# A change to a kernel

A Trainium2 kernel in Tile. Each change is traced through the code before it is run; then its result is given, and at the end why.

## The inputs

From the reference program:

~~~python
kernel_name = 'mk_adj_resnorm_d1_adj_512_9267eb'
def setup_inputs(seed: int = 0):
    np.random.seed(seed)
    _w = jnp.asarray
    def _rec_inputs():
        import jax
        import jax.numpy as jnp
        _gk = jax.random.key(seed)
        x = -0.0002928 + 1 * jax.random.normal(jax.random.fold_in(_gk, 1), (16, 1024, 512), jnp.float32)
        _w = (1.0 + jnp.arange(1024, dtype=jnp.float32)) ** -0.5
        _w = _w / _w.mean()
        _pij = jnp.clip(0.00390625 * _w[:, None] * _w[None, :], 0.0, 1.0)
        _a = jax.random.uniform(jax.random.fold_in(_gk, 2), (1024, 1024)) < _pij
        _af = _a.astype(jnp.float32)
        adj = _af
        return x, adj
    x, adj = _rec_inputs()
    def _L0_gnn_setup():
        import jax, jax.numpy as jnp
        import numpy as np
        B, N, D, H = (4, 2048, 512, 8)
        HD = D // H
        key = jax.random.key(seed)
        ks = jax.random.split(key, 10)
        x = jax.random.normal(ks[0], (B, N, D), dtype=jnp.float32)
        adj = (jax.random.uniform(ks[1], (N, N)) < 0.1).astype(jnp.float32)
        s = 1.0 / np.sqrt(D)
        Wq = jax.random.normal(ks[2], (D, D), dtype=jnp.float32) * s
        Wk = jax.random.normal(ks[3], (D, D), dtype=jnp.float32) * s
        Wv = jax.random.normal(ks[4], (D, D), dtype=jnp.float32) * s
        Wo = jax.random.normal(ks[5], (D, D), dtype=jnp.float32) * s
        bq = jnp.zeros((D,), jnp.float32)
        bk = jnp.zeros((D,), jnp.float32)
        bv = jnp.zeros((D,), jnp.float32)
        bo = jnp.zeros((D,), jnp.float32)
        return {'x': x, 'adj': adj, 'Wq': Wq, 'bq': bq, 'Wk': Wk, 'bk': bk, 'Wv': Wv, 'bv': bv, 'Wo': Wo, 'bo': bo}
    _L0_gnn_all = _L0_gnn_setup()
    _L0_gnn_in = {k: v for k, v in _L0_gnn_all.items() if k in ('Wq', 'bq', 'Wk', 'bk', 'Wv', 'bv', 'Wo', 'bo', )}
    del _L0_gnn_all
    return {
        "x": x,
        "adj": adj,
        "L0_gnn_Wq": _L0_gnn_in["Wq"],
        "L0_gnn_bq": _L0_gnn_in["bq"],
        "L0_gnn_Wk": _L0_gnn_in["Wk"],
        "L0_gnn_bk": _L0_gnn_in["bk"],
        "L0_gnn_Wv": _L0_gnn_in["Wv"],
        "L0_gnn_bv": _L0_gnn_in["bv"],
        "L0_gnn_Wo": _L0_gnn_in["Wo"],
        "L0_gnn_bo": _L0_gnn_in["bo"],
    }
~~~

## The kernel

This version passes the check below. Parts that the changes do not touch are left out, as marked.

~~~python
from contextlib import ExitStack
import concourse.bass as bass
import concourse.tile as tile
from concourse import mybir
from concourse.bass import ds, ts
from concourse.bass_types import dram_disjoint_views
from concourse.masks import make_identity
from concourse._compat import with_exitstack
F32 = mybir.dt.float32
BF16 = mybir.dt.bfloat16
I32 = mybir.dt.int32
AF = mybir.ActivationFunctionType
OP = mybir.AluOpType
AX = mybir.AxisListType
HEADS = 8
EPS = 1e-5
NEG = 1e9
LIMIT = 31.0
RANGE = 1e-25, 1e25
OWN = (1, 2, 2, 3, 4, 5, 5, 7)
BLOCKS = (0, 0, 0, 0, 0, 0, 1, 5)
DEGREE = (8, 8, 8, 8, 8, 8, 16, 80)
AHEAD = 8
KG_BUFS, Q_BUFS, PV_BUFS, Y_BUFS = 8, 7, 5, 5
NO_ROW = 65536.0
LAZY = 2
SPILL = range(102, 112)
SORTED_AT = range(-13, 0)
AHEAD_LAST = 9
ROWS = 3
EARLY = 13
FIRST = 11
LEAD_IN = 34
SEGMENT = 64
EDGES_FROM = (-17, -16, -15, -14, -13, -12, -11, -18)
PRODUCT = 0.86
SUM = 0.87
TRANSPOSE = 0.44
LEAD_SHARE = 3.45
LISTS_SHARE = 5.4
LAST_SHARE = 3.0
P = 128
def tile_general(tc, ident, W, wq, wk, wv, bias_qk, bo_bc, x, adj, out):
    nc = tc.nc
    B, N, D = x.shape
    HD = D // HEADS
    NPAIR = D // P
    NT = N // P
    HALF = N // 2
    scale = 1.0 / HD ** 0.5
    with tc.tile_pool(name="gwork", bufs=1) as work, tc.tile_pool(name="gsmall", bufs=2) as small, \
            tc.tile_pool(name="gpsum", bufs=1, space=bass.MemoryType.PSUM) as psum:
        W = dict(W)
        for name, w in (("q", wq), ("k", wk), ("v", wv)):
            W[name] = work.tile([P, NPAIR, D], F32, name=f"g_w{name}")
            nc.sync.dma_start(W[name], w.rearrange("(c p) e -> p c e", p=P))
        neg_half = work.tile([P, 1], F32, name="g_neg_half")
        nc.gpsimd.memset(neg_half, -0.5)
        with tc.For_i(0, B, 1) as b:
            xs = work.tile([P, NT, D], F32, name="g_x")
            nc.sync.dma_start(xs, x[ds(b, 1), :, :].rearrange("o (t p) d -> p (o t) d", p=P))
            xT = work.tile([P, NPAIR, N], F32, name="g_xT")
            for c in range(NPAIR):
                p = psum.tile([P, 2, HALF], F32, tag="g_big", name=f"g_pxT_{c}", bufs=3)
# ... lines 65 to 67 left out
            v = work.tile([P, NT, D], F32, name="g_v")
            for t in range(NT):
                p = psum.tile([P, 2, HALF], F32, tag="g_big", name=f"g_pv_{t}", bufs=3)
# ... lines 71 to 73 left out
            oT = work.tile([P, NPAIR, N], F32, name="g_oT")
            for hp in range(NPAIR):
                qk = []
                for i, name in enumerate("qk"):
                    p = psum.tile([P, 2, HALF], F32, tag="g_big", name=f"g_p{name}_{hp}", bufs=3)
# ... lines 79 to 84 left out
                    s = work.tile([P, N], F32, tag=f"g_{name}T", name=f"g_{name}T_{hp}")
                    k = i * NPAIR + hp
                    nc.vector.tensor_scalar(
                        s, p.rearrange("p a n -> p (a n)"), bias_qk[:, k:k + 1], scale if i == 0 else 1.0,
                        op0=OP.add, op1=OP.mult,
                    )
                    qk.append(s)
                q, k = qk
                for qt in range(NT):
                    m = work.tile([P, N], F32, tag="g_m", name=f"g_m_{hp}_{qt}", bufs=2)
                    nc.sync.dma_start(m, adj[ds(qt * P, P), :])
                    nc.gpsimd.tensor_scalar(m, m, -1.0, NEG, op0=OP.add, op1=OP.mult)
                    av = psum.tile([P, P], F32, tag="g_av", name=f"g_av_{hp}_{qt}")
                    for h in range(2):
                        sc = psum.tile([P, 2, HALF], F32, tag="g_big", name=f"g_sc_{hp}_{qt}_{h}", bufs=3)
                        for n in range(2):
                            nc.tensor.matmul(
                                sc[:, n, :], q[ts(h, HD), ts(qt, P)], k[ts(h, HD), ts(n, HALF)], start=True, stop=True
                            )
                        e = work.tile([P, N], F32, tag="g_e", name=f"g_e_{hp}_{qt}_{h}", bufs=2)
                        st = small.tile([P, 3], F32, name="g_st")
# ... lines 106 to 112 left out
                        pt = psum.tile([P, 2, HALF], F32, tag="g_big", name=f"g_pt_{hp}_{qt}_{h}", bufs=3)
                        for t in range(NT):
                            nc.tensor.transpose(pt[:, t // 4, ts(t % 4, P)], e[:, ts(t, P)], ident)
                        eT = work.tile([P, NT, P], F32, tag="g_eT", name=f"g_eT_{hp}_{qt}_{h}", bufs=2)
                        nc.scalar.copy(eT.rearrange("p t q -> p (t q)"), pt.rearrange("p a n -> p (a n)"))
                        for t in range(NT):
                            nc.tensor.matmul(
# ... lines 120 to 123 left out
            for t in range(NT):
                p = psum.tile([P, 2, HALF], F32, tag="g_big", name=f"g_po_{t}", bufs=3)
# ... lines 126 to 130 left out
                stats = small.tile([P, nc.vector.BN_STATS_DIM], F32, name="g_stats")
                mv = small.tile([P, nc.vector.BN_AGGR_DIM], F32, name="g_mv")
                nc.vector.bn_stats(stats, y)
                nc.vector.bn_aggr(mv, stats)
                rstd = small.tile([P, 1], F32, name="g_rstd")
                nc.vector.tensor_scalar(rstd, mv[:, 1:2], EPS, None, op0=OP.add)
                nc.gpsimd.tensor_tensor(rstd, rstd, neg_half, op=OP.pow)
                nc.vector.tensor_scalar(y, y, mv[:, 0:1], rstd, op0=OP.subtract, op1=OP.mult)
            nc.sync.dma_start(out[ds(b, 1), :, :].rearrange("o (t p) d -> p (o t) d", p=P), xs)
@with_exitstack
# ... lines 141 to 154 left out
):
    nc = tc.nc
    B, N, D = x.shape
    HD = D // HEADS
    NPAIR = D // P
    NT = N // P
    HALF = N // 2
    HD2 = D // 2
    scale = 1.0 / HD ** 0.5
    assert N == 1024 and D == 512 and HD == 64 and max(BLOCKS) <= NT
    NS = sum(BLOCKS)
    NB = NS + sum(OWN)
    first = [sum(BLOCKS[:t]) for t in range(NT)]
    own = [sum(OWN[:t]) for t in range(NT)]
    const = ctx.enter_context(tc.tile_pool(name="const", bufs=1))
    ident = const.tile([P, P], F32, name="ident")
    make_identity(nc, ident)
    W = {}
    for name in "qo":
        W[name] = const.tile([P, NPAIR, D], F32, name=f"w{name}")
    bias_qk = const.tile([P, 2 * NPAIR], F32, name="bias_qk")
    bo_bc = const.tile([P, D], F32, name="bo_bc")
    flag = const.tile([1, 1], I32, name="flag")
    def broadcast(t, v):
        nc.scalar.dma_start(t, bass.AP(tensor=v.tensor, offset=v.offset, ap=[[0, P], [1, D]]))
    def load_w(t, w):
        nc.scalar.dma_start(t, w.rearrange("(c p) e -> p c e", p=P))
    with ExitStack() as main:
        one = main.enter_context(tc.tile_pool(name="one", bufs=1))
        work = main.enter_context(tc.tile_pool(name="work", bufs=1))
        small = main.enter_context(tc.tile_pool(name="small", bufs=4))
        psum = main.enter_context(tc.tile_pool(name="psum", bufs=1, space=bass.MemoryType.PSUM))
        dram = main.enter_context(tc.tile_pool(name="dram", bufs=1, space=bass.MemoryType.DRAM))
        def fill_psum(name):
            return psum.tile([P, HALF], F32, tag="fill", name=name, bufs=3)
        neg_half = one.tile([P, 1], F32, name="neg_half")
        nc.gpsimd.memset(neg_half, -0.5)
        neg_one = one.tile([P, 1], F32, name="neg_one")
        nc.gpsimd.memset(neg_one, -1.0)
        mean = one.tile([P, 1], F32, name="mean")
        nc.gpsimd.memset(mean, 1.0 / N)
        place = one.tile([P, N], F32, name="place")
        nc.gpsimd.iota(place, pattern=[[1, N]], base=1, channel_multiplier=0, allow_small_or_imprecise_dtypes=True)
        placed = one.tile([P, max(BLOCKS)], F32, name="placed")
        nc.gpsimd.iota(placed, pattern=[[P, max(BLOCKS)]], base=1, channel_multiplier=1, allow_small_or_imprecise_dtypes=True)
        query = one.tile([P, NT], F32, name="query")
        nc.gpsimd.iota(query, pattern=[[P, NT]], base=0, channel_multiplier=1, allow_small_or_imprecise_dtypes=True)
        before = one.tile([P, P], F32, name="before")
        bq_bc = one.tile([P, D], F32, name="bq_bc")
        bk_norm = one.tile([P, 1], F32, name="bk_norm")
        B11, B21, B22, T1, T2, T3, T4 = (
            work.tile([P, 2, D], F32, tag=name, name=name, bufs=1) for name in ("b11", "b21", "b22", "t1", "t2", "t3", "t4")
        )
        B12 = [None]
        A11, A12, A21, A22 = (W["q"][:, ts(i, 2), ts(j, HD2)] for i in range(2) for j in range(2))
        U2, U3, U4 = (one.tile([P, 2, HD2], F32, name=name) for name in ("u2", "u3", "u4"))
        U1, mixed = A12, [False]
        sums = one.tile([P, NS, P], F32, name="sums")
        key_row = one.tile([P, NB], I32, name="key_row")
        query_row = one.tile([P, NS], I32, name="query_row")
        absent = one.tile([P, NB - NS], F32, name="absent")
        check = one.tile([P, 2 * NT + 2], F32, name="check")
        lone = one.tile([P, 1], F32, name="lone")
        lone_norm = one.tile([P, B], F32, name="lone_norm")
        ends = one.tile([P, 2, B], F32, name="ends")
        asked, ranked = (one.tile([P, NT, 2], F32, name=name) for name in ("asked", "ranked"))
        key, rank = (one.tile([P, NT], F32, name=name) for name in ("key", "rank"))
        rank_row, asked_row = (one.tile([P, NT], I32, name=name) for name in ("rank_row", "asked_row"))
        ADJ = []
        gmax = one.tile([P, B], F32, name="gmax")
        kv_rows = [dram.tile([N + 1, 2 * D], F32, name=f"kv_rows_{i}") for i in range(ROWS)]
        q_rows = [dram.tile([N, D], F32, name=f"q_rows_{i}") for i in range(ROWS)]
        order = dram.tile([N, 2], F32, name="order")
# ... lines 228 to 230 left out
        spill = [dram.tile([P, D], F32, name=f"spill_{i}") for i in range(len(SPILL))]
        residual = [dram.tile([P, D], F32, name=f"residual_{i}") for i in range(B * NT - SPILL[0])]
        zero = work.tile([1, D], F32, tag="q", name="zero", bufs=3)
        nc.gpsimd.memset(zero, 0.0)
        ROWS_OF = {}
        def loads():
            load_w(W["q"], wq)
            broadcast(bq_bc, bq)
            yield
            B12[0] = work.tile([P, 2, D], F32, tag="kv", name="b12", bufs=4)
            load_w(B11, wk[0:HD2, :])
            load_w(B21, wk[HD2:D, :])
            load_w(B12[0], wv[0:HD2, :])
            load_w(B22, wv[HD2:D, :])
            for _ in range(3):
                yield
            load_w(W["o"], wo)
            for i in range(ROWS):
                nc.scalar.dma_start(kv_rows[i][N:N + 1, 0:D], zero)
            nc.vector.tensor_scalar(before, place[:, 0:P], -1.0, query[:, 0:1], op0=OP.add, op1=OP.is_gt)
            yield
            nc.vector.tensor_tensor(T1, B12[0], B11, op=OP.subtract)
            yield
            nc.vector.tensor_tensor(T2, B22, T1, op=OP.subtract)
            yield
            nc.vector.tensor_tensor(T3, B22, B12[0], op=OP.subtract)
            nc.vector.tensor_tensor(T4, B21, T2, op=OP.subtract)
            yield
            nc.vector.tensor_tensor(U3, A22, A12, op=OP.subtract)
            nc.vector.tensor_tensor(U1, A12, A11, op=OP.subtract)
            yield
            nc.vector.tensor_tensor(U2, A22, U1, op=OP.subtract)
            nc.vector.tensor_tensor(U4, A21, U2, op=OP.subtract)
            nc.vector.tensor_tensor(bq_bc[:, HD2:], bq_bc[:, HD2:], bq_bc[:, 0:HD2], op=OP.subtract)
            mixed[0] = True
            yield
            broadcast(bo_bc, bo)
            for name, k in (("bias_rows", 2 * NPAIR), ("bv_rows", NPAIR)):
                ROWS_OF[name] = work.tile([k, D], F32, tag="y", name=name, bufs=Y_BUFS)[:, 0:P]
# ... lines 270 to 273 left out
        def bias_setup():
            bk_bc = work.tile([P, D], F32, tag="y", name="bk_bc", bufs=Y_BUFS)
            broadcast(bk_bc, bk)
            yield
            n4 = small.tile([P, NPAIR], F32, name="bk_norms", bufs=1)
# ... lines 279 to 288 left out
            bv_col = one.tile([P, NPAIR], F32, name="bv_col")
            nc.vector.tensor_copy(bv_col, pb[:, 2 * NPAIR:3 * NPAIR])
            bvb = work.tile([P, NPAIR, P], F32, tag="y", name="bvb", bufs=Y_BUFS)
# ... lines 292 to 300 left out
        def later(k, fn):
            plan.setdefault(now[0] + k, []).append(fn)
        def later_last(k, fn):
            rest.setdefault(now[0] + k, []).append(fn)
        def ranks():
            yield
            for t in range(NT):
                ADJ.append(work.tile([P, N], F32, tag="kvg", name=f"adj_{t}", bufs=KG_BUFS))
                nc.gpsimd.dma_start(ADJ[t], adj[ds(t * P, P), :])
            zeros = small.tile([P, 2 * NT], F32, name="order_first", bufs=1)
# ... lines 311 to 320 left out
            keys = work.tile([P, N], F32, tag="kv", name="keys", bufs=4)
# ... lines 322 to 324 left out
            for t in range(NT):
                nc.tensor.matmul(pk[t // 4][:, ts(t % 4, P)], keys[:, ts(t, P)], ident, start=True, stop=True)
            row = work.tile([P, N], F32, tag="kv", name="key_of", bufs=4)
            for i in range(2):
                nc.scalar.copy(row[:, ts(i, HALF)], pk[i])
            yield
            def scatter(t):
                nc.gpsimd.indirect_dma_start(
                    out=order_views[t], out_offset=bass.IndirectOffsetOnAxis(ap=rank_row[:, t:t + 1], axis=0),
                    in_=asked[:, t, :], in_offset=None,
                )
# ... lines 336 to 354 left out
        def checks():
            for t in range(NT):
                a = ADJ[t]
                nc.scalar.activation(a, a, AF.Square, bias=neg_one, scale=2.0)
                nc.scalar.activation(a, a, AF.Square, bias=neg_one, accum_out=check[:, t:t + 1])
                yield
                nc.gpsimd.memset(a, 0.0)
        listed = set()
        def edges(t):
            nb, J, K = BLOCKS[t], DEGREE[t], OWN[t]
            v = work.tile([P, N], F32, tag="kvg", name=f"codes_{t}", bufs=KG_BUFS)
# ... lines 366 to 371 left out
            st = small.tile([P, 4], F32, name="est")
            deg, end, lim, off = (st[:, i:i + 1] for i in range(4))
            kl = small.tile([P, J + 2], F32, tag=f"kl{J}", name=f"kl_{t}", bufs=2 if J == 8 else 1)
            yield
            if J > SEGMENT:
                assert J <= N // SEGMENT * 16 <= D
                found = work.tile([P, D], F32, tag="o", name=f"found_{t}", bufs=2)[:, 0:N // SEGMENT * 16]
                for i in range(N // SEGMENT):
# ... lines 380 to 386 left out
            for r in range(J // 8):
                nc.vector.max(out=kl[:, ts(r, 8)], in_=v)
                if r < J // 8 - 1:
                    nc.vector.scalar_tensor_tensor(
                        v, v, kl[:, r * 8 + 7:r * 8 + 8], v, op0=OP.is_lt, op1=OP.mult
                    )
                    if J <= SEGMENT or r % 3 == 2:
                        yield
            if J > SEGMENT:
                nc.vector.tensor_scalar(found[:, 0:J], kl[:, 0:J], 0.0, None, op0=OP.is_gt)
                nc.vector.tensor_reduce(st[:, 0:1], found[:, 0:J], axis=AX.X, op=OP.add)
                nc.vector.tensor_tensor(check[:, 2 * NT + 1:], ranked[:, t, 1:2], st[:, 0:1], op=OP.subtract)
            kr = small.tile([P, max(OWN)], F32, tag="kr", name=f"kr_{t}", bufs=2)
            nc.vector.tensor_scalar(off, kl[:, 0:1], 0.0, N + 1.0, op0=OP.is_le, op1=OP.mult)
# ... lines 401 to 410 left out
            if not nb:
                nc.vector.tensor_copy(check[:, NT + t:NT + t + 1], deg)
                listed.add(t)
                return
            yield
            po = fill_psum(f"poff_{t}")
            nc.tensor.matmul(po[:, 0:1], before, deg, start=True, stop=True)
            yield
            nc.vector.tensor_copy(off, po[:, 0:1])
# ... lines 420 to 426 left out
            of = work.tile([P, nb * P], F32, tag=f"of{nb}", name=f"of_{t}", bufs=1)
# ... lines 428 to 431 left out
            step = min(nb, HALF // (J + 2))
            assert step * J <= D
            for i0 in range(0, nb, step):
                n = min(step, nb - i0)
                g0 = first[t] + i0
                pg = fill_psum(f"pe_{t}_{i0}")
                g = pg[:, 0:n * (J + 2)].rearrange("p (n j) -> p n j", n=n)
                for i in range(n):
                    nc.tensor.matmul(g[:, i, :], of[:, ts(i0 + i, P)], kl, start=True, stop=True)
                yield
                e = small.tile([P, 2, n], F32, tag=f"ee{n}", name=f"ee_{t}_{i0}", bufs=2)
                m = work.tile([P, D], F32, tag="qk", name=f"em_{t}_{i0}", bufs=2)[:, 0:n * J].rearrange("p (n j) -> p n j", n=n)
                nc.vector.tensor_tensor(e[:, 0, :], placed[:, i0:i0 + n], g[:, :, J], op=OP.subtract)
                nc.vector.tensor_tensor(
                    m, place[:, None, 0:J].to_broadcast([P, n, J]), e[:, 0, :, None].to_broadcast([P, n, J]),
# ... lines 447 to 454 left out
            for i0 in range(0, nb, 4):
# ... lines 456 to 459 left out
                yield
                nc.scalar.copy(
                    sums[:, first[t] + i0:first[t] + i0 + n, :], pt[:, 0:n * P].rearrange("p (n q) -> p n q", n=n)
                )
            listed.add(t)
        X, XT, SX, KV, VSUM, NRM, Y, OT, PS = {}, {}, {}, {}, {}, {}, {}, {}, {}
        set_up = {}
        def load_x(b, t):
            if b < B:
                X[b, t] = work.tile([P, D], F32, tag="x", name=f"x_{b}_{t}", bufs=3)
                nc.sync.dma_start(X[b, t], x[b, ds(t * P, P), :])
        def transpose_x(b, t):
            def pe():
                xs = X.pop((b, t))
                p = fill_psum(f"pxT_{b}_{t}")
                for c in range(NPAIR):
                    nc.tensor.transpose(p[:, ts(c, P)], xs[:, ts(c, P)], ident)
                def out():
                    XT[b, t] = work.tile([P, D], F32, tag="xT", name=f"xT_{b}_{t}", bufs=4)
                    nc.scalar.copy(XT[b, t], p)
                    n = b * NT + t + 3
                    load_x(n // NT, n % NT)
                    if t % 2 and (b, t) != (0, 1):
                        later(1, combine)
                def combine():
                    if (b, t) != (0, 3) and last_s.get((b * NT + t) // 2 - 1) is None:
                        later(1, combine)
                        return
                    s = [work.tile([P, HD2], F32, tag=f"s{i}", name=f"s{i}_{b}_{t}", bufs=1 + i // 4) for i in (1, 2, 3, 4)]
                    x0, x1 = XT[b, t - 1], XT[b, t]
                    nc.vector.tensor_tensor(s[0], x1[:, 0:HD2], x1[:, HD2:D], op=OP.add)
                    nc.vector.tensor_tensor(s[2], x0[:, 0:HD2], x1[:, 0:HD2], op=OP.subtract)
                    nc.vector.tensor_tensor(s[1], s[0], x0[:, 0:HD2], op=OP.subtract)
                    nc.vector.tensor_tensor(s[3], x0[:, HD2:D], s[1], op=OP.subtract)
                    SX[b, t // 2] = s
                later(1, out)
            return [(TRANSPOSE, pe, None)]
        def q_psum(name):
            return psum.tile([P, HALF], F32, tag="xq", name=name, bufs=1)
        q_done, last_s = {}, {}
        def product(name, lhs, w, out):
            def unit(c):
                if c == 0:
                    PS[name] = q_psum(name) if name == "pq_0_0" else fill_psum(name)
                p = PS[name]
                nc.tensor.matmul(p, lhs()[:, ts(c, P)], w[:, c, :], start=(c == 0), stop=(c == NPAIR - 1))
                if c == NPAIR - 1:
                    del PS[name]
                    later(1, lambda: out(p))
            return [(PRODUCT, lambda c=c: unit(c), None) for c in range(NPAIR)]
        def squares(name, s, sums, scale=1.0):
            sq = work.tile([P, D], F32, tag="ysq", name=f"sq_{name}", bufs=1)
            for h in range(NPAIR):
                nc.scalar.activation(sq[:, ts(h, P)], s[:, ts(h, P)], AF.Square, scale=scale, accum_out=sums[:, h:h + 1])
        def norm(b, t, k):
            if b not in NRM:
                NRM[b] = work.tile([P, NT, NPAIR], F32, tag="nrm", name=f"nrm_{b}", bufs=2)
            squares(f"k_{b}_{t}", k, NRM[b][:, t, :])
        def pair(b, j):
            tt = 2 * j, 2 * j + 1
            R = {}
            def new_kv(i):
                KV[b, tt[i]] = work.tile([P, 2 * D], F32, tag="kv", name=f"kv_{b}_{tt[i]}", bufs=4)
                return KV[b, tt[i]]
            def out_q(i, p):
                assert gathered[0] >= NB * (b - ROWS + 1)
                assert not mixed[0]
                q = work.tile([P, D], F32, tag="q", name=f"q_{b}_{tt[i]}", bufs=3)
                nc.vector.tensor_tensor(q, p, bq_bc, op=OP.add)
                later(1, lambda: nc.sync.dma_start(q_rows[b % ROWS][ds(tt[i] * P, P), :], q))
                q_done[b, j] = True
            def out_k(i, p):
                kv = new_kv(i)
                nc.scalar.copy(kv[:, 0:D], p)
                later_last(1, lambda: norm(b, tt[i], kv[:, 0:D]))
            def out_v(i, p):
                nc.scalar.copy(KV[b, tt[i]][:, D:], p)
                send(i)
            def send(i):
                kv = KV[b, tt[i]]
                later(1, lambda: nc.sync.dma_start(kv_rows[b % ROWS][ds(tt[i] * P, P), :], kv))
                R["sent"] = R.get("sent", 0) + 1
                if R["sent"] == 2:
                    later(1, add_v)
                    if j == NT // 2 - 1:
                        later(2, lambda: urgent.append(mean_pe))
            def add_v():
                kv = [KV.pop((b, t))[:, D:] for t in tt]
                if j == 0:
                    VSUM[b] = work.tile([P, D], F32, tag="vsum", name=f"vsum_{b}", bufs=1)
                    nc.vector.tensor_tensor(VSUM[b], kv[0], kv[1], op=OP.add)
                else:
                    for v in kv:
                        nc.vector.tensor_tensor(VSUM[b], VSUM[b], v, op=OP.add)
            def mean_pe():
                p = fill_psum(f"pm_{b}")
                nc.tensor.matmul(p[0:1, :], mean, VSUM.pop(b), start=True, stop=True)
                def out():
                    m = work.tile([1, D], F32, tag="q", name=f"mean_{b}", bufs=3)
                    nc.scalar.copy(m, p[0:1, :])
                    nc.sync.dma_start(kv_rows[b % ROWS][N:N + 1, D:], m)
                    set_up[b] = True
                    nc.vector.tensor_reduce(gmax[:, b:b + 1], NRM.pop(b), axis=AX.XY, op=OP.max)
                later(1, out)
            def lhs(i):
                return lambda: XT[b, tt[i]]
            n = b * NT + 2 * j + 2
            xt = [u for t in (n, n + 1) if t < B * NT for u in transpose_x(t // NT, t % NT)]
            if (b, j) == (0, 0):
                q0, q1 = (product(f"pq_{b}_{tt[i]}", lhs(i), W["q"], lambda p, i=i: out_q(i, p)) for i in range(2))
                def plain(i, name, top, bottom, out):
                    def unit(c):
                        if c == 0:
                            PS[name] = fill_psum(name)
                        w = top() if c < 2 else bottom
                        nc.tensor.matmul(PS[name], XT[b, tt[i]][:, ts(c, P)], w[:, c % 2, :], start=(c == 0), stop=(c == 3))
                        if c == 3:
                            p = PS.pop(name)
                            later(1, lambda: out(i, p))
                    return [(PRODUCT, lambda c=c: unit(c), None) for c in range(NPAIR)]
                units = q0 + q1 + xt
                for i in range(2):
                    units += plain(i, f"pk_{i}", lambda: B11, B21, out_k)
                for i in range(2):
                    units += plain(i, f"pv_{i}", lambda: B12[0], B22, out_v)
                return units
            def a(i, h):
                return XT[b, tt[i]][:, ts(h, HD2)]
            def unit(bank, left, right, first, after, need):
                def pe():
                    if first:
                        R[bank] = fill_psum(f"p{bank}_{b}_{j}") if bank[0] == "p" else psum.tile(
                            [P, HALF], F32, tag=bank, name=f"{bank}_{b}_{j}", bufs=1
                        )
                    l = left()
                    for c in range(2):
                        nc.tensor.matmul(
                            R[bank], l[:, ts(c, P)], right[:, c, :], start=(first and c == 0), stop=(c == 1),
                            skip_group_check=True,
                        )
                    later(1, after)
                return [(2 * PRODUCT, pe, lambda: (need is None or need in R) and (b, j) in SX)]
            def temp(name):
                R[name] = work.tile([P, D], F32, tag=name, name=f"{name}_{b}_{j}", bufs=1)
                return R[name]
            def out_e():
                nc.scalar.copy(temp("e"), R["x"])
            def out_w():
                nc.vector.tensor_tensor(temp("w"), R["p6"], R["e"], op=OP.add)
            def out_g():
                nc.vector.tensor_tensor(temp("g"), R["p7"], R["w"], op=OP.add)
            def out_k1():
                kv = KV[b, tt[1]]
                nc.vector.tensor_tensor(kv[:, 0:D], R["p4"], R["g"], op=OP.add)
                send(1)
                later_last(1, lambda: norm(b, tt[1], kv[:, 0:D]))
            def out_v1():
                nc.vector.tensor_tensor(new_kv(1)[:, D:], R["z"], R["g"], op=OP.add)
                R["v1"] = True
            def out_v0():
                nc.vector.tensor_tensor(KV[b, tt[0]][:, D:], R["z"], R["w"], op=OP.add)
                send(0)
            def s(i):
                return lambda: SX[b, j][i - 1]
            L, RIGHT = slice(0, HD2), slice(HD2, D)
            def prefill():
                R["xq"] = q_psum(f"xq_{b}_{j}")
                nc.scalar.copy(R["xq"], bq_bc)
            def q_unit(bank, left, right, after, need=None):
                def pe():
                    if bank in (L, RIGHT):
                        out, first = R["xq"][:, bank], False
                    else:
                        R[bank] = out = fill_psum(f"{bank}_{b}_{j}")[:, L]
                        first = True
                    l = left()
                    for c in range(2):
                        nc.tensor.matmul(
                            out, l[:, ts(c, P)], right[:, c, :], start=(first and c == 0), stop=(c == 1),
                            skip_group_check=True,
                        )
                    later(1, after)
                return [(PRODUCT, pe, lambda: need is None or need in R)]
            def new_q(i):
                R["q", i] = work.tile([P, D], F32, tag="q", name=f"q_{b}_{tt[i]}", bufs=3)
                return R["q", i]
            def q_e():
                nc.scalar.copy(new_q(0)[:, L], R["xq"][:, L])
                R["qe"] = True
            def q_w():
                q = R["q", 0]
                nc.vector.tensor_tensor(q[:, RIGHT], R["q6"], q[:, L], op=OP.add)
            def q_11():
                nc.scalar.copy(R["q", 0][:, L], R["xq"][:, L])
            def q_g():
                nc.vector.tensor_tensor(new_q(1)[:, L], R["q7"], R["q", 0][:, RIGHT], op=OP.add)
            def q_22():
                last_s[b * NT // 2 + j] = True
                q = R["q", 1]
                nc.vector.tensor_tensor(q[:, RIGHT], R["xq"][:, RIGHT], q[:, L], op=OP.add)
                R["q22"] = True
            def q_21():
                q = R["q", 1]
                nc.vector.tensor_tensor(q[:, L], R["q4"], q[:, L], op=OP.add)
                later(1, lambda: store_q(1))
            def q_12():
                q = R["q", 0]
                nc.vector.tensor_tensor(q[:, RIGHT], R["xq"][:, RIGHT], q[:, RIGHT], op=OP.add)
                later(1, lambda: store_q(0))
                q_done[b, j] = True
            def store_q(i):
                assert gathered[0] >= NB * (b - ROWS + 1)
                nc.sync.dma_start(q_rows[b % ROWS][ds(tt[i] * P, P), :], R["q", i])
            before_this = (b, j - 1) if j else (b - 1, NT // 2 - 1)
            units = []
            units += unit("x", lambda: a(0, 0), B11, True, out_e, None)
            units += [(0.0, prefill, lambda: mixed[0] and before_this in q_done)]
            units += unit("p6", s(2), T2, True, out_w, None)
            units += q_unit(L, lambda: a(0, 0), A11, q_e)
            units += unit("x", lambda: a(0, 1), B21, False, lambda: out_k(0, R["x"]), "e")
            units += q_unit("q6", s(2), U2, q_w, "qe")
            units += unit("p7", s(3), T3, True, out_g, None)
            units += q_unit(L, lambda: a(0, 1), A21, q_11, "qe")
            units += xt
            units += unit("z", s(1), T1, True, out_v1, None)
            units += q_unit("q7", s(3), U3, q_g)
            units += q_unit(RIGHT, s(1), U1, q_22)
            units += unit("p4", lambda: a(1, 1), T4, True, out_k1, None)
            units += q_unit("q4", lambda: a(1, 1), U4, q_21, "q22")
            units += unit("z", s(4), B22, False, out_v0, "v1")
            units += q_unit(RIGHT, s(4), A22, q_12, "q22")
            return units
        loaded, half = {}, []
        def gather_x(y, b, t):
            nc.gpsimd.indirect_dma_start(
                out=y, out_offset=None, in_=x_rows,
                in_offset=bass.IndirectOffsetOnAxis(ap=asked_row[:, t:t + 1], axis=0), element_offset=b * N * D,
            )
        def sort_residual(i):
            y = work.tile([P, D], F32, tag="y", name=f"y_sorted_{i}", bufs=Y_BUFS)
            gather_x(y, *divmod(SPILL[0] + i, NT))
            later(2, lambda: nc.sync.dma_start(residual[i], y))
        def load_y(b, t, k=None):
            if k is None:
                Y[b, t] = work.tile([P, D], F32, tag="y", name=f"y_{b}_{t}", bufs=Y_BUFS)
            else:
                Y[b, t] = work.tile([P, 2, D], F32, tag=f"t{k % 4 + 1}", name=f"y_{b}_{t}", bufs=1)[:, 0, :]
            loaded[b, t] = now[0]
            if b * NT + t >= SPILL[0]:
                nc.sync.dma_start(Y[b, t], residual[b * NT + t - SPILL[0]])
            else:
                gather_x(Y[b, t], b, t)
        def reload(b, t, k):
            OT[b, t] = work.tile([P, D], F32, tag="ewg"[k % 3], name=f"oTs_{b}_{t}", bufs=1)
            nc.sync.dma_start(OT[b, t], spill[b * NT + t - SPILL[0]])
            load_y(b, t, k)
            later(2, lambda: done.append((b, t)))
        def finish(b, t):
            biased = not fronts and now[0] < total
            if now[0] >= total:
                nc.vector.tensor_tensor(Y[b, t], Y[b, t], bo_bc, op=OP.add)
            fronts_then = bool(fronts)
            def out(p):
                OT.pop((b, t))
                y = Y[b, t]
                single = fronts or now[0] > total + 3
                if single:
                    st = small.tile([P, 5], F32, name="stats", bufs=6)
                else:
                    second = bool(half)
                    if not second:
                        half.append([small.tile([P, 2, 5], F32, name="stats_2", bufs=3)])
# ... lines 732 to 735 left out
                nc.vector.scalar_tensor_tensor(
                    y, bo_bc if fronts_then else p, 1.0, y, op0=OP.mult, op1=OP.add, accum_out=st[:, 0:1]
                )
                def centre():
                    nc.vector.tensor_scalar(st[:, 1:2], st[:, 0:1], -1.0 / D, None, op0=OP.mult)
                def spread():
                    sq = work.tile([P, D], F32, tag="ysq", name=f"ysq_{b}_{t}", bufs=1)
                    nc.scalar.activation(sq, y, AF.Square, bias=st[:, 1:2], accum_out=st[:, 2:3])
                def variance():
                    nc.vector.tensor_scalar(st[:, 2:3], st[:, 2:3], 1.0 / D, EPS, op0=OP.mult, op1=OP.add)
                def power():
                    nc.gpsimd.tensor_tensor(st[:, 3:4], st[:, 2:3], neg_half, op=OP.pow)
                def shift():
                    nc.vector.tensor_tensor(st[:, 4:5], st[:, 3:4], st[:, 1:2], op=OP.mult)
                def norm_out():
                    nc.scalar.activation(y, y, AF.Identity, bias=st[:, 4:5], scale=st[:, 3:4])
                    later(2, store)
                def store():
                    nc.gpsimd.indirect_dma_start(
                        out=out_rows[b, t], out_offset=bass.IndirectOffsetOnAxis(ap=asked_row[:, t:t + 1], axis=0),
                        in_=y, in_offset=None, element_offset=b * N * D,
                    )
                    del Y[b, t]
                later(1, centre)
                later_last(2, spread)
                later(3, variance)
                if single:
                    later(4, power)
                    later(5, shift)
                    later_last(6, norm_out)
                elif second:
                    mate_shift, mate_norm_out = half.pop()[1]
                    def powers():
                        nc.gpsimd.tensor_tensor(
                            st2[:, :, 3:4], st2[:, :, 2:3], neg_half[:, :, None].to_broadcast([P, 2, 1]), op=OP.pow
                        )
                    def shifts():
                        mate_shift()
                        shift()
                    later(4, powers)
                    later(6, shifts)
                    later_last(6, mate_norm_out)
                    later_last(7, norm_out)
                else:
                    mine = half[0]
                    mine.append((shift, norm_out))
                    def alone():
                        if half and half[0] is mine:
                            half.pop()
                            power()
                            later(2, shift)
                            later_last(3, norm_out)
                    later(6, alone)
            units = product(f"po_{b}_{t}", lambda: OT[b, t], W["o"], out)
            if biased:
                def bias():
                    nc.tensor.matmul(
                        PS[f"po_{b}_{t}"], ident[:, 0:1].to_broadcast([P, P]), bo_bc, start=False, stop=False
                    )
                units.insert(2, (PRODUCT, bias, None))
            return units
        KG, QG, PV, PSUM, QT, RDEN = {}, {}, {}, {}, {}, {}
        blocks = [(b, t, i) for b in range(B) for t in range(NT) for i in range(OWN[t] + BLOCKS[t])]
        def gather(n):
            b, t, i = blocks[n]
            assert t in listed
            if i == 0:
                tag, bufs = ("qt", Q_BUFS) if fronts or t % 2 else ("x", 3)
                QT[b, t] = work.tile([P, D], F32, tag=tag, name=f"qt_{b}_{t}", bufs=bufs)
                nc.gpsimd.indirect_dma_start(
# ... lines 806 to 810 left out
            else:
                g = first[t] + i - OWN[t]
                tag, bufs = ("qt", Q_BUFS) if fronts or i % 2 else ("xT", 4)
                QG[n] = work.tile([P, D], F32, tag=tag, name=f"qg_{n}", bufs=bufs)
                nc.gpsimd.indirect_dma_start(
                    out=QG[n], out_offset=None, in_=q_rows[b % ROWS],
                    in_offset=bass.IndirectOffsetOnAxis(ap=query_row[:, g:g + 1], axis=0),
                )
            tag, bufs = ("kvg", KG_BUFS) if fronts or n % 5 % 2 == 0 else ("kv", 4)
            KG[n] = work.tile([P, 2 * D], F32, tag=tag, name=f"kvg_{n}", bufs=bufs)
            nc.gpsimd.indirect_dma_start(
                out=KG[n], out_offset=None, in_=kv_rows[b % ROWS],
                in_offset=bass.IndirectOffsetOnAxis(ap=key_row[:, g:g + 1], axis=0),
                bounds_check=N, oob_is_err=False,
            )
        S = {}
        QK = {}
        def products(n):
            b, t, i = blocks[n]
            if t == 0 and i == 0:
                norms = small.tile([P, NPAIR], F32, tag="lone", name=f"lone_{b}", bufs=1)
                later_last(0, lambda q=QT[b, t]: squares(f"q_{b}", q, norms, lone))
                later(2, lambda: nc.vector.tensor_reduce(lone_norm[:, b:b + 1], norms, axis=AX.X, op=OP.max))
            if i < OWN[t]:
                q = QT[b, t] if i < OWN[t] - 1 else QT.pop((b, t))
            else:
                q = QG.pop(n)
            QK[n] = work.tile([P, D], F32, tag="qk", name=f"qk_{n}", bufs=2)
            nc.vector.tensor_tensor(QK[n], q, KG[n][:, 0:D], op=OP.mult)
        def scores(n):
            S[n] = small.tile([P, HEADS], F32, tag="s", name=f"s_{n}", bufs=4)
            nc.vector.tensor_reduce(S[n], QK.pop(n).rearrange("p (h d) -> p h d", d=HD), axis=AX.X, op=OP.add)
        def exponentials(n):
            b, t, i = blocks[n]
            if i == 0:
                PV[n] = work.tile([P, D + HEADS], F32, tag="pv0", name=f"pv_{n}", bufs=3)
            else:
                PV[n] = work.tile([P, D + HEADS], F32, tag="pv", name=f"pv_{n}", bufs=PV_BUFS)
            bias = absent[:, own[t] + i:own[t] + i + 1] if i < OWN[t] else 0.0
            nc.scalar.activation(PV[n][:, D:], S.pop(n), AF.Exp, bias=bias, scale=scale)
        def by_act(n):
            b, t, i = blocks[n]
            return 0 < i < OWN[t] or n < total - NB and (n % 2 == 0 or n < NB // 2)
        def weigh(n):
            v, pv = KG.pop(n), PV[n]
# ... lines 856 to 866 left out
        def add_own(n):
            b, t, i = blocks[n]
            pv = PV.pop(n)
            if i == 0:
                PV[b, t] = pv
            else:
                nc.vector.tensor_tensor(PV[b, t], PV[b, t], pv, op=OP.add)
        def add_up(n):
            b, t, i = blocks[n]
            i -= OWN[t]
            if i == 0:
                PSUM[b, t] = psum.tile([P, 2, HALF], F32, tag="sum", name=f"sum_{b}_{t}", bufs=1)
            m, pv = sums[:, first[t] + i, :], PV.pop(n)
            kw = dict(start=(i == 0), stop=(i == BLOCKS[t] - 1))
            nc.tensor.matmul(PSUM[b, t][:, 0, 0:HD2], m, pv[:, 0:HD2], **kw)
            nc.tensor.matmul(PSUM[b, t][:, 1, 0:HD2 + HEADS], m, pv[:, HD2:], **kw)
        def normalise(b, t):
            pv = PV.pop((b, t))
            o = work.tile([P, D], F32, tag="o", name=f"o_{b}_{t}", bufs=2)
            if t == 0:
                RDEN[b] = small.tile([P, NT, HEADS], F32, tag="rden", name=f"rden_{b}", bufs=1)
# ... lines 888 to 903 left out
            def transpose():
# ... lines 905 to 907 left out
                def out():
                    OT[b, t] = work.tile([P, D], F32, tag="oT", name=f"oT_{b}_{t}", bufs=LAZY + 2)
                    nc.scalar.copy(OT[b, t], p)
                    if b * NT + t in SPILL:
                        later(1, lambda: nc.sync.dma_start(spill[b * NT + t - SPILL[0]], OT.pop((b, t))))
                        spilled.append((b, t))
                    else:
                        later(1, lambda: done.append((b, t)))
# ... lines 916 to 923 left out
        def guard():
            g = small.tile([P, 4], F32, name="g", bufs=1)
# ... lines 926 to 933 left out
            m = small.tile([4, 1], F32, name="gm", bufs=1)
# ... lines 935 to 939 left out
            r = small.tile([1, 10], F32, name="r", bufs=1)
# ... lines 941 to 955 left out
            g = small.tile([P, 4], F32, name="gr", bufs=1)
# ... lines 957 to 1072 left out
_INS = ['x', 'adj', 'L0_gnn_Wq', 'L0_gnn_bq', 'L0_gnn_Wk', 'L0_gnn_bk', 'L0_gnn_Wv', 'L0_gnn_bv', 'L0_gnn_Wo', 'L0_gnn_bo']
_OUTS = [((16, 1024, 512), 'float32')]
def kernel(**inputs):
# ... lines 1076 to 1082 left out
    for name in _INS:
        a = _np.ascontiguousarray(inputs[name])
        arrays[f"in_{name}_dram"] = a
        args.append(nc.dram_tensor(f"in_{name}_dram", a.shape, _mybir.dt.from_np(a.dtype), kind="ExternalInput").ap())
    for i, (shape, dtype) in enumerate(_OUTS):
        dt = _mybir.dt.from_np(_np.dtype(dtype))
        args.append(nc.dram_tensor(f"out_{i}_dram", shape, dt, kind="ExternalOutput").ap())
# ... lines 1090 to 1095 left out
~~~

## The check

Each version is built for the chip and then run in the instruction-level simulator with its race detector on. The run must end, and the outputs must be finite and agree with the reference within bounds. A version can fail by a data race, a semaphore race, a deadlock, NaN or inf, wrong values, a read of memory that it has not written, or a refusal by the build. The simulator fills memory that was never written with NaN and refuses most reads of bytes that still belong to an earlier tile. Tile gives a tile its slot at its first write; tiles of one tag take their slots in the order in which the code first writes them, while other ready work may be reordered; a deadlock over slots is found when the kernel is built.

## Change 1, to the kernel above

~~~diff
--- before.py
+++ after.py
@@ -249,13 +249,7 @@
                 nc.scalar.dma_start(kv_rows[i][N:N + 1, 0:D], zero)
             nc.vector.tensor_scalar(before, place[:, 0:P], -1.0, query[:, 0:1], op0=OP.add, op1=OP.is_gt)
             yield
-            nc.vector.tensor_tensor(T1, B12[0], B11, op=OP.subtract)
-            yield
-            nc.vector.tensor_tensor(T2, B22, T1, op=OP.subtract)
-            yield
-            nc.vector.tensor_tensor(T3, B22, B12[0], op=OP.subtract)
-            nc.vector.tensor_tensor(T4, B21, T2, op=OP.subtract)
-            yield
+            assert len(q_plain) == 2
             nc.vector.tensor_tensor(U3, A22, A12, op=OP.subtract)
             nc.vector.tensor_tensor(U1, A12, A11, op=OP.subtract)
             yield
@@ -263,6 +257,14 @@
             nc.vector.tensor_tensor(U4, A21, U2, op=OP.subtract)
             nc.vector.tensor_tensor(bq_bc[:, HD2:], bq_bc[:, HD2:], bq_bc[:, 0:HD2], op=OP.subtract)
             mixed[0] = True
+            prefill(0, 1)
+            yield
+            nc.vector.tensor_tensor(T1, B12[0], B11, op=OP.subtract)
+            yield
+            nc.vector.tensor_tensor(T2, B22, T1, op=OP.subtract)
+            yield
+            nc.vector.tensor_tensor(T3, B22, B12[0], op=OP.subtract)
+            nc.vector.tensor_tensor(T4, B21, T2, op=OP.subtract)
             yield
             broadcast(bo_bc, bo)
             for name, k in (("bias_rows", 2 * NPAIR), ("bv_rows", NPAIR)):
@@ -496,7 +498,10 @@
             return [(TRANSPOSE, pe, None)]
         def q_psum(name):
             return psum.tile([P, HALF], F32, tag="xq", name=name, bufs=1)
-        q_done, last_s = {}, {}
+        XQ, last_s, q_plain = {}, {}, []
+        def prefill(b, j):
+            XQ[b, j] = q_psum(f"xq_{b}_{j}")
+            nc.scalar.copy(XQ[b, j], bq_bc)
         def product(name, lhs, w, out):
             def unit(c):
                 if c == 0:
@@ -526,8 +531,8 @@
                 assert not mixed[0]
                 q = work.tile([P, D], F32, tag="q", name=f"q_{b}_{tt[i]}", bufs=3)
                 nc.vector.tensor_tensor(q, p, bq_bc, op=OP.add)
+                q_plain.append(i)
                 later(1, lambda: nc.sync.dma_start(q_rows[b % ROWS][ds(tt[i] * P, P), :], q))
-                q_done[b, j] = True
             def out_k(i, p):
                 kv = new_kv(i)
                 nc.scalar.copy(kv[:, 0:D], p)
@@ -622,13 +627,10 @@
             def s(i):
                 return lambda: SX[b, j][i - 1]
             L, RIGHT = slice(0, HD2), slice(HD2, D)
-            def prefill():
-                R["xq"] = q_psum(f"xq_{b}_{j}")
-                nc.scalar.copy(R["xq"], bq_bc)
             def q_unit(bank, left, right, after, need=None):
                 def pe():
                     if bank in (L, RIGHT):
-                        out, first = R["xq"][:, bank], False
+                        out, first = XQ[b, j][:, bank], False
                     else:
                         R[bank] = out = fill_psum(f"{bank}_{b}_{j}")[:, L]
                         first = True
@@ -639,24 +641,24 @@
                             skip_group_check=True,
                         )
                     later(1, after)
-                return [(PRODUCT, pe, lambda: need is None or need in R)]
+                return [(PRODUCT, pe, lambda: (b, j) in XQ and (need is None or need in R))]
             def new_q(i):
                 R["q", i] = work.tile([P, D], F32, tag="q", name=f"q_{b}_{tt[i]}", bufs=3)
                 return R["q", i]
             def q_e():
-                nc.scalar.copy(new_q(0)[:, L], R["xq"][:, L])
+                nc.scalar.copy(new_q(0)[:, L], XQ[b, j][:, L])
                 R["qe"] = True
             def q_w():
                 q = R["q", 0]
                 nc.vector.tensor_tensor(q[:, RIGHT], R["q6"], q[:, L], op=OP.add)
             def q_11():
-                nc.scalar.copy(R["q", 0][:, L], R["xq"][:, L])
+                nc.scalar.copy(R["q", 0][:, L], XQ[b, j][:, L])
             def q_g():
                 nc.vector.tensor_tensor(new_q(1)[:, L], R["q7"], R["q", 0][:, RIGHT], op=OP.add)
             def q_22():
                 last_s[b * NT // 2 + j] = True
                 q = R["q", 1]
-                nc.vector.tensor_tensor(q[:, RIGHT], R["xq"][:, RIGHT], q[:, L], op=OP.add)
+                nc.vector.tensor_tensor(q[:, RIGHT], XQ[b, j][:, RIGHT], q[:, L], op=OP.add)
                 R["q22"] = True
             def q_21():
                 q = R["q", 1]
@@ -664,30 +666,30 @@
                 later(1, lambda: store_q(1))
             def q_12():
                 q = R["q", 0]
-                nc.vector.tensor_tensor(q[:, RIGHT], R["xq"][:, RIGHT], q[:, RIGHT], op=OP.add)
+                nc.vector.tensor_tensor(q[:, RIGHT], XQ[b, j][:, RIGHT], q[:, RIGHT], op=OP.add)
                 later(1, lambda: store_q(0))
-                q_done[b, j] = True
+                following = (b, j + 1) if j < NT // 2 - 1 else (b + 1, 0)
+                if following[0] < B:
+                    later_last(0, lambda: prefill(*following))
             def store_q(i):
                 assert gathered[0] >= NB * (b - ROWS + 1)
                 nc.sync.dma_start(q_rows[b % ROWS][ds(tt[i] * P, P), :], R["q", i])
-            before_this = (b, j - 1) if j else (b - 1, NT // 2 - 1)
             units = []
             units += unit("x", lambda: a(0, 0), B11, True, out_e, None)
-            units += [(0.0, prefill, lambda: mixed[0] and before_this in q_done)]
             units += unit("p6", s(2), T2, True, out_w, None)
             units += q_unit(L, lambda: a(0, 0), A11, q_e)
             units += unit("x", lambda: a(0, 1), B21, False, lambda: out_k(0, R["x"]), "e")
+            units += unit("p7", s(3), T3, True, out_g, None)
             units += q_unit("q6", s(2), U2, q_w, "qe")
-            units += unit("p7", s(3), T3, True, out_g, None)
             units += q_unit(L, lambda: a(0, 1), A21, q_11, "qe")
-            units += xt
             units += unit("z", s(1), T1, True, out_v1, None)
             units += q_unit("q7", s(3), U3, q_g)
             units += q_unit(RIGHT, s(1), U1, q_22)
+            units += xt
             units += unit("p4", lambda: a(1, 1), T4, True, out_k1, None)
+            units += q_unit(RIGHT, s(4), A22, q_12, "q22")
+            units += unit("z", s(4), B22, False, out_v0, "v1")
             units += q_unit("q4", lambda: a(1, 1), U4, q_21, "q22")
-            units += unit("z", s(4), B22, False, out_v0, "v1")
-            units += q_unit(RIGHT, s(4), A22, q_12, "q22")
             return units
         loaded, half = {}, []
         def gather_x(y, b, t):
~~~

### Trace

1. Hunks in order.
 (a) `loads`: T1..T4 (tags t1..t4, SBUF) move from before U1..U4 to after them. `assert len(q_plain) == 2` enters before the U subtractions, and `prefill(0, 1)` follows `mixed[0] = True`.
 (b) `q_done` is replaced by `XQ` and `q_plain`, and `prefill` becomes an outer function that writes PSUM tag "xq", bufs=1.
 (c) `out_q` appends to `q_plain`.
 (d) `q_unit` and its readers use `XQ[b, j]`, with a new gate `(b, j) in XQ`.
 (e) `q_12` schedules the next prefill with `later_last(0, ...)`.
 (f) The prefill unit is removed. `q6` goes after `p7`, `xt` goes after the U1 product, and the `q_12` product and `q4` change places around `z`.

2. Names. `prefill` and `q_plain` are read inside the generator `loads`, after one or more yields. They are bound in the kernel body beside `q_psum`, as were `q_done` and other names used late. The diff removes every `q_done` line, and `following` is local to `q_12`, hence bound per pair. Nothing is unbound.

3. Is W["q"] altered in place while plain products still need it? `U1 = A12` is written by `tensor_tensor(U1, A12, A11)`. The plain products pq_0_0 and pq_0_1 read all of W["q"]. `out_q` runs one step after the last matmul of each, so `len(q_plain) == 2` proves that all eight matmuls and both `bq_bc` additions have been traced. Tile orders the later writes behind them. U3 is taken before U1 overwrites A12; U2 = A22 - U1 and U4 = A21 - U2 follow. If the pace were slow the assert would stop the build, so its timing matters (step 5).

4. Arithmetic of T. T1 = B12-B11, T2 = B22-T1, T3 = B22-B12, T4 = B21-T2: same operands and order. B12 in tag "kv" (bufs=4) lives longer in trace order. T3 depends only on loaded weights, so T3's own operands tie the slot's release to no later kv tile.

5. Can a product read T2 before it is traced? Formerly the removed unit, gated by `mixed[0]`, stood before `p6`, and all T writes preceded `mixed[0]`. Now `p6` of (0,1) has only the gate `(b, j) in SX`.
 Counting calls of `loads` from 0: call 0 loads wq; call 1 loads the B blocks; calls 2 and 3 are empty; call 4 does wo and `before`; call 5 the assert, U3, U1; call 6 U2, U4, prefill; call 7 T1; call 8 T2; call 9 T3, T4.
 Pair (0,0) holds 8 q units (6.88), 2 transposes (0.88) and 16 plain units (13.76), 21.52 in all. The first x unit adds 1.72, so `p6` starts at 23.24. With LEAD_SHARE = 3.45 per step, six steps give 20.7 and seven give 24.15, so `p6` falls in the seventh step of product work.
 Transposes of tiles 0 and 1 come first, with `out` one step later, so q units plausibly begin at step 2. Then `p6` lands in step 8, the step of T2. `p7` starts at 21.52+1.72+1.72+0.86+1.72 = 27.54, against 27.6 after eight steps, so step 9 or 10, with T3 at call 9. T1 is wanted by `z` and T4 by `p4`, both later.
 The pump order and first step are in left-out lines, so no printed line proves this; the margin is thin.

6. The assert at call 5, on the same count: q units take 6.88, just under two steps (6.9), so steps 2 and 3, with `out_q` for i=1 at step 4. That is one step before the assert. A start at step 1 would leave more room here but put `p6` in step 7, before T2. The two needs agree for a start at 2.

7. Bank xq. pq_0_0 writes all 512 columns with `start=(c == 0)`, so the has_written bits of every quadrant and column are set. `prefill` is a ScalarE write, which leaves the bits alone, and every later product there has `first` False, so it accumulates on the bias. The Trainium skill's PSUM page states both halves of that. `prefill(0, 1)` takes the slot after the read in `out_q(0)`, already traced by step 3's assert.

8. Is the next prefill traced after the last read of the present bank? Reads are `q_e`, `q_11`, `q_22`, `q_12`. `q_12` is the last product on the bank and schedules the prefill after its own addition. Does `later_last(0, ...)` run in the same step? `products` already schedules with delay 0; the draining loop is left out. bufs=1 makes Tile wait for the reader before the ScalarE copy.

9. New q order. The RIGHT product with s4 and A22 needs "q22", so `q_22` has read s1·U1 plus bias before s4 accumulates. `q_g` reads `q0[:, RIGHT]` before `q_12` overwrites it: q7 is two q units earlier and each output has delay 1. `q4` is gated on "q22", so `q_21` overwrites `q1[:, L]` only after `q_22` read it. `q_w` must precede `q_g`: q6 remains before q7, with L, z between.

10. Could `q6` after `p7` starve "fill" (bufs=3)? p6, p7, q6 are first written in that order; `out_w` needs p6 and e, `out_g` needs p7 and w, `q_w` needs q6 and q0. None depends on a later fill tile, so there is no cycle.

11. `xt` after the U1 product: `combine` for the next pair waits for `last_s` of this one, set in `q_22`. By then the s1, s2 and s3 products are traced; s4 has two slots. XT has four: two for this pair, two for the next. `XT[b, tt[1]]` is still read by p4 and q4, without depending on the new tiles.

12. The assert in `store_q`: the first store formerly followed the q4 product before the last z, and now follows the `q_12` product in that same position. Row reuse is asked for no sooner. The "q" tag (bufs=3) sees the same sequence q0, q1 per pair.

13. Weighing. Data flow, bank reuse and slot order close on printed lines. The riskiest new access is `p6` of (0,1) reading T2 with no gate; the pace count puts it in the step where T2 is written, and no printed line closes it. Should it come earlier, the first failure would be a read of an unwritten tile. The schedule consistent with the new assert favours the write coming first, so a pass is forecast, with modest confidence.

Verdict before the run: it passes the check (chance of passing: 60 in 100).

### Result

The version read memory that it had not written, or went out of bounds.

~~~text
RuntimeError: Attempt to read data for sbuf tensor t2_101 (id: 25) accessed memory that's uninitialized
~~~

## Trying a fix

Steps 5 and 13 found this fault: `t2_101` in the message is the tile `T2` that `p6` of pair (0,1) reads. The repair has to hold every T product until all four T tiles are traced; a gate in `unit` covers T1, T3 and T4 too.

~~~diff
--- before.py
+++ after.py
@@ -266,4 +266,5 @@
             nc.vector.tensor_tensor(T3, B22, B12[0], op=OP.subtract)
             nc.vector.tensor_tensor(T4, B21, T2, op=OP.subtract)
+            t_made.append(True)
             yield
             broadcast(bo_bc, bo)
@@ -499,5 +500,5 @@
         def q_psum(name):
             return psum.tile([P, HALF], F32, tag="xq", name=name, bufs=1)
-        XQ, last_s, q_plain = {}, {}, []
+        XQ, last_s, q_plain, t_made = {}, {}, [], []
         def prefill(b, j):
             XQ[b, j] = q_psum(f"xq_{b}_{j}")
@@ -604,5 +605,5 @@
                         )
                     later(1, after)
-                return [(2 * PRODUCT, pe, lambda: (need is None or need in R) and (b, j) in SX)]
+                return [(2 * PRODUCT, pe, lambda: (bank == "x" or t_made) and (need is None or need in R) and (b, j) in SX)]
             def temp(name):
                 R[name] = work.tile([P, D], F32, tag=name, name=f"{name}_{b}_{j}", bufs=1)
~~~

No `p6`, `p7`, `z` or `p4` product can now be traced before T4, so Tile sees each T write first. The gate opens at call 9 of `loads`, the call at which `mixed[0]` formerly opened the prefill gate before `p6`, so pair (0,1) should wait no longer than in the passing kernel. The risk left is a second fault in the new product order, hidden by the first; the build already accepted that order with an earlier `p6`, so a pass is likely. Chance of passing: 84 in 100.

The patched version passed the check.

The run confirms that the gate cures the fault in the simulator; the patched version was not run on a chip. The reorder and the early `prefill` stay. The repair did not have to hold every T product until all four tiles were traced: each product needs only the T tile that it reads to be traced first. One flag for all four tiles holds `p6` behind T3 and T4 as well in trace order, although it does not read them. If the left-out pump takes the units in order, the q products of (0,1) that stand behind `p6` wait for the flag too. That a false gate holds a unit back, and that (0,1) waits no longer than before, rest on that pump, and no run tested each gated bank alone.

## Why change 1 failed

The rule comes from the code and from Tile's tracing: a read depends on writes traced before it, so a matmul traced before the write of its operand gets no wait for it. Before the change `mixed[0]`, set after all four T writes, stood in front of these products. A chip would meet the same fault: stale SBUF bytes would stand in for T2 and spoil k and v rows of that pair (not run).

The trace in hindsight. Step 5 reached the right place and the right question, then let it through. It stated that `p6` "has only the gate `(b, j) in SX`" and that "no printed line proves this". It nevertheless relied on a start at step 2, which puts `p6` in the very step of T2, and step 13 forecast that the write comes first. Neither the start nor the order within a step was established. Steps 6 and 13 used the new assert as support, but that assert only shows that both `out_q` calls were traced before the U writes; an earlier start satisfies it too, so it does not put T2 before `p6`.

The printed code gave a firmer comparison. Before the change T2 was in call 6, T3 and T4 in call 7 and `mixed[0] = True` in call 9, so the removed gate held `p6` behind all of them, provided that the left-out pump takes the units in order. Afterwards T2 came two calls later with that gate gone. `combine` also exempts `(0, 3)` from the `last_s` wait, so the SX gate adds no such wait for this pair. The patched version puts a condition on the T writes back in `unit`, where the products that read them are made.

To carry over. When a change removes a gate from a build-time schedule or delays the writes it covered, list every later reader and what still holds it behind those writes. A reader held back only by pacing is unproven: unless a count from the code puts the write first in the trace, a read of unwritten memory is the failure to look for.
